# A change to a kernel

A Trainium2 kernel in raw Bass. Each change is traced through the code before it is run; then its result is given, and at the end why.

## The inputs

From the reference program:

~~~python
kernel_name = 'mk_vit_tower_d1_tok_img256_r4_03af98'
~~~

The reference program's inputs, by name, type and shape:

~~~text
x: float32 [4, 1, 1024, 64]
L0_tok_d_gamma_batched: float32 [1024, 1024]
L0_tok_Wq: float32 [64, 64]
L0_tok_bq: float32 [64]
L0_tok_Wk: float32 [64, 64]
L0_tok_bk: float32 [64]
L0_tok_Wv: float32 [64, 64]
L0_tok_bv: float32 [64]
L0_tok_Wo: float32 [64, 64]
L0_tok_bo: float32 [64]
L0_tok_prelu_a: float32 []
L0_attn_qkv_w: float32 [64, 192]
L0_attn_qkv_b: float32 [192]
L0_attn_proj_w: float32 [64, 64]
L0_attn_proj_b: float32 [64]
L0_attn_rpb_table: float32 [127, 8]
L0_ffn_gamma: float32 [64]
L0_ffn_beta: float32 [64]
L0_ffn_Wr: float32 [64, 8]
L0_ffn_br: float32 [8]
L0_ffn_W1: float32 [8, 64, 128]
L0_ffn_b1: float32 [8, 128]
L0_ffn_W2: float32 [8, 128, 64]
L0_ffn_b2: float32 [8, 64]
~~~

## The kernel

This version passes the check below. Parts that the changes do not touch are left out, as marked.

~~~python
import math
import numpy as np
import concourse.bass as bass
from concourse import mybir
from contextlib import ExitStack
def vit_tower_kernel(nc, x_t, gamma_t, tok_pack, aug_pack, up_pack, wide_pack, b2_rows, rpb_rev, out):
    fp32 = mybir.dt.float32
    bf16 = mybir.dt.bfloat16
    ALU = mybir.AluOpType
    ACT = mybir.ActivationFunctionType
    AX = mybir.AxisListType.X
    P = 128
    D, N_ALL = x_t.shape
    T = gamma_t.shape[0]
    B = N_ALL // T
    NT = T // P
    HALF = T // 2
# ... lines 18 to 20 left out
    PARTS = 3
    E = b2_rows.shape[0] // PARTS
    HID = wide_pack.shape[0]
    TERMS = 6
    ROWS = TERMS * DH
    UPPER = P // 2
    MAXROWS = ROWS + PARTS
    RING = 4
    VC = 32
# ... lines 30 to 37 left out
    PHASES = (slice(0, 1), slice(1, B - 1), slice(B - 1, B))
# ... lines 39 to 41 left out
    v_scratch = nc.dram_tensor("v_padded", [G, P, NT * VC], fp32).ap()
    o_scratch = nc.dram_tensor("outputs", [G, VC, T], fp32).ap()
    r_scratch = nc.dram_tensor("inverse_sums", [G, T], fp32).ap()
    m_scratch = nc.dram_tensor("maxima", [2, P * VC], bf16).ap()
    f_scratch = nc.dram_tensor("bias_parts", [G, PARTS, FW], bf16).ap()
    out_v = out.rearrange("(n p) d -> p n d", p=P)
    ctx = ExitStack()
    with ctx:
        def sb(name, shape, dt):
            return ctx.enter_context(nc.sbuf_tensor(name, shape, dt))
        def sem(name):
            return ctx.enter_context(nc.semaphore(name))
        gamma_sb = sb("gamma_sb", [P, NT, T], fp32)
# ... lines 55 to 63 left out
        bv_b = sb("bv_b", [D, 2, P], fp32)
        qkv_w = sb("qkv_w", [P, 3 * D], fp32)
        qkv_b = sb("qkv_b", [1, 3 * D], fp32)
# ... lines 67 to 73 stand in the diff
        alpha = wide_w[:, E * D + D:E * D + D + 1]
        proj_s = wide_w[:, E * D + D + 1:E * D + 2 * D + 1]
        proj_b, gam_c, bet_c = (wide_w[:, E * D + 2 * D + i:E * D + 2 * D + i + 1] for i in (1, 2, 3))
        br_b = wide_w[:, E * D + 2 * D + 4:E * D + 2 * D + 4 + E]
        b1_s = wide_w[:, E * D + 2 * D + 4 + E:E * D + 2 * D + 4 + 2 * E]
        proj_diag = sb("proj_diag", [D, D], fp32)
        ones_f = sb("ones_f", [D, P], fp32)
        proj_bb = sb("proj_bb", [P, D], fp32)
        b2_r = sb("b2_r", [P, D], fp32)
        b2_rest = sb("b2_rest", [P, D], fp32)
        b2_p = sb("b2_p", [P, PARTS, 2, D], bf16)
# ... lines 85 to 87 left out
        f_p = sb("f_p", [NH, PARTS, FW], bf16)
        ident = sb("ident", [P, P], fp32)
# ... lines 90 to 112 left out
        hn_t = sb("hn_t", [P, HALF], fp32)
# ... lines 114 to 117 left out
        v_pad = sb("v_pad", [P, NH, NT, VC], fp32)
        q_ring = sb("q_ring", [P, RING, T], bf16)
        k_ring = sb("k_ring", [P, RING, T], bf16)
        x_ring = sb("x_ring", [P, RING, PARTS, P], bf16)
        v_ring = sb("v_ring", [P, RING, NT, VC], fp32)
# ... lines 123 to 125 left out
        SQ = VC
        max_p = sb("max_p", [P, 2, SQ], bf16)
        max_t = sb("max_t", [P, 2, SQ], bf16)
        o_t = sb("o_t", [P, 2, 2 * P], fp32)
        sums = sb("sums", [P, B, D], fp32)
        inverse = sb("inverse", [P, B, D], fp32)
# ... lines 132 to 138 stand in the diff
        lg2 = sb("lg2", [P, B * NT, E], fp32)
        eq = sb("eq", [P, B * NT, E], fp32)
        hot1 = sb("hot1", [P, B * NT, E], fp32)
# ... lines 142 to 153 left out
        w_p = sb("w_p", [P, B, NT // 2, 2, UPPER], bf16)
# ... lines 155 to 157 left out
        ps = ctx.enter_context(nc.psum_tensor("ps", [P, 8, 512], fp32))
# ... lines 159 to 164 left out
        pool_seq = sem("pool_seq")
        dve_seq = sem("dve_seq")
        act_seq = sem("act_seq")
        consts_ready = sem("consts_ready")
# ... lines 169 to 172 left out
        pads_ready = sem("pads_ready")
        f_ready = sem("f_ready")
        b2_ready = sem("b2_ready")
# ... lines 176 to 207 left out
        qk_stored = [sem(f"qk_stored{i}") for i in range(PARTS)]
# ... lines 209 to 232 left out
        up_loaded = sem("up_loaded")
        proj_half = sem("proj_half")
        proj_done = sem("proj_done")
# ... lines 236 to 243 stand in the diff
        w_split = sem("w_split")
        w_turned = sem("w_turned")
        w_t_copied = sem("w_t_copied")
# ... lines 247 to 255 left out
        res_seq = sem("res_seq")
# ... lines 257 to 261 left out
        S1A, S2A, PVB = 0, 4, 7
        def key_bank(s, j):
# ... lines 264 to 271 stand in the diff
            return 7 if n == B - 1 else 5
        def up_bank(k):
# ... lines 274 to 276 left out
        def _(sp):
# ... lines 278 to 280 left out
            def load_x(b):
                cols = slice(T * b, T * (b + 1))
# ... lines 283 to 286 left out
            for i in range(NT // 2):
                sp.dma_start(gamma_sb[:, 2 * i:2 * i + 2, :], gamma_v[:, 2 * i:2 * i + 2, :]
# ... lines 289 to 294 left out
            for j in range(2):
                sp.dma_start(b2_r[UPPER * j:UPPER * j + PARTS * E, :], b2_rows).then_inc(small_loaded, 16)
            for b in range(2, B):
                load_x(b)
            sp.dma_start(up_w[:, 0:UPS + E], up_pack).then_inc(up_loaded, 16)
# ... lines 300 to 304 left out
            def load_operands(g, u):
                for j in range(2):
                    rows = slice(UPPER * j, UPPER * j + ROWS)
# ... lines 308 to 318 left out
            def send_max_rows(turned, par, u, between):
# ... lines 320 to 324 left out
                for j in range(2):
                    sp.dma_start(q_ring[UPPER * j + ROWS:UPPER * j + MAXROWS, u, HALF * j:HALF * (j + 1)],
                                 m_scratch[par, PARTS * HALF * j:PARTS * HALF * (j + 1)].rearrange(
                                     "(i n) -> i n", i=PARTS)).then_inc(max_rows[par][j], 16)
# ... lines 329 to 350 left out
            for b in range(B):
# ... lines 352 to 367 left out
                if b == 0:
# ... lines 369 to 372 left out
                    sp.wait_ge(pads_ready, 1)
# ... lines 374 to 415 left out
            for b in range(B):
                halves = 2 if b == B - 1 else 1
                rows = NT // halves
                for i in range(halves):
                    sp.wait_ge(out_ready, b + 1 + i)
                    cols = slice(NT // 2 // halves * i, NT // 2 // halves * (i + 1))
                    for j in range(2):
                        first = NT * b + NT // 2 * j
                        sp.dma_start(out_v[:, first + cols.start:first + cols.stop, :],
# ... lines 425 to 429 left out
        def _(pool):
# ... lines 431 to 435 left out
            gp = nc.gpsimd
            def ones_where(m, base, pattern, mult):
                return gp.affine_select(out=m, in_=m, compare_op=ALU.not_equal, fill=1.0, base=base,
                                        pattern=pattern, channel_multiplier=mult)
            after(gp.memset(ident[:, :], 0.0))
            ones_where(ident[:, :], 0, [[-1, P]], 1).then_inc(ident_ready, 1)
            for m, value in ((f_diff[:, :], 0.0), (b2_p[:, :, :, :], 0.0),
                             (k_ring[UPPER // 2:UPPER, :, :], 1.0), (k_ring[UPPER + UPPER // 2:P, :, :], 1.0)):
# ... lines 444 to 450 stand in the diff
            pool.wait_ge(pads_ready, 1)
            for m in (ident_b[:, :], pick[:, :, :]):
                after(gp.memset(m, 0.0))
            after(ones_where(ident_b[:, :], 0, [[-1, P]], 1))
            after(ones_where(flip_b[:, :], 1 - P, [[1, P]], 1))
            for j in range(2):
                for i in range(PARTS):
                    after(ones_where(pick[:, :, :], -UPPER * j - E * i, [[-1, E], [0, HID]], 1))
            gp.memset(ones_done[:, :], 0.0).then_inc(consts_ready, 1)
            pool.wait_ge(wide_loaded, 16)
            pool.wait_ge(ident_ready, 1)
            gp.tensor_scalar(proj_diag[:, :], ident[0:D, 0:D], proj_b[0:D, :], None, ALU.mult).then_inc(diag_ready, 1)
            pool.wait_ge(tables_ready, 1)
            def power(n):
                par = n % 2
                pool.wait_ge(vare_ready, n + 1)
                gp.tensor_tensor(rstd[:, par, :], vare[:, par, :], half_pow[:, :], ALU.pow).then_inc(rstd_ready, 1)
            for n in range(B):
                power(n)
            def bias_residual(b):
                h_b = h_all[:, NT * b:NT * (b + 1), :]
                pool.wait_ge(bias_kept, 1)
                pool.wait_ge(xc_ready, b + 1)
                gp.tensor_tensor(h_b, h_b, proj_bb[:, :].rearrange("p (m d) -> p m d", m=1).to_broadcast([P, NT, D]),
                                 ALU.add).then_inc(h_biased, 1)
            def split_maxima(g2, v):
# ... lines 477 to 481 left out
                def step(n, ins):
                    ins.then_inc(max_seq, 1)
                    pool.wait_ge(max_seq, k + n)
                p0, p1, p2 = (max_p[:, v, 0:PARTS * NT].rearrange("p (j i m) -> p j i m", j=2, i=PARTS)[:, :, i, :]
                              for i in range(PARTS))
                full, rest, zero = (m.rearrange("p (j c) -> p j c", j=2)
                                    for m in (nmax[:, v, :], max_rest[:, v, :], zeros[:, :]))
                step(1, gp.tensor_tensor(p0, full, zero, ALU.add))
                step(2, gp.tensor_tensor(rest, full, p0, ALU.subtract))
                step(3, gp.tensor_tensor(p1, rest, zero, ALU.add))
                gp.tensor_tensor(p2, rest, p1, ALU.subtract).then_inc(max_split, 1)
# ... lines 493 to 500 left out
            def scale_attention(b):
                pool.wait_ge(ao_loaded[b // (B - 1)], 4 * 16 * (1 if b == B - 1 else B - 1))
                gp.tensor_tensor(ao_all[:, b, :], ao_all[:, b, :], inv_all[:, b, :], ALU.mult).then_inc(ao_scaled, 1)
            def square_late(b):
# ... lines 505 to 507 left out
                gp.tensor_tensor(sq[:, :, :], xc[:, n % 2, :, :], xc[:, n % 2, :, :], ALU.mult).then_inc(sq_ready, 1)
# ... lines 509 to 524 left out
        def _(act):
            A = nc.scalar
            def square(n):
                act.wait_ge(xc_ready, n + 1)
                act.wait_ge(var_ready, n)
                A.activation(sq[:, :, :], xc[:, n % 2, :, :], ACT.Square).then_inc(sq_ready, 1)
            def flat(a, b, rows=P):
                return ps[0:rows, a:b, :].rearrange("p a n -> p (a n)")
            def leave_k(b):
# ... lines 534 to 536 left out
                A.activation(k_t[:, b % 2, :], flat(5, 7), ACT.Identity, bias=kq_b).then_inc(k_copied, 1)
            def leave_ret(n):
                act.wait_ge(tok_summed, (n + 1) * NT)
                act.wait_ge(y_turned, n)
                A.activation(ret_t[:, :], ps[:, 4, :], ACT.Copy).then_inc(ret_copied, 1)
            def leave_hn(n):
                act.wait_ge(hn_turned, n + 1)
                act.wait_ge(vv_done, n)
                A.activation(hn_t[:, :], ps[:, turn_bank(n), :], ACT.Copy).then_inc(hn_t_copied, 1)
            def high_part(n):
# ... lines 547 to 549 left out
                A.activation(qk_h[:, :], flat(5, 7), ACT.Identity, bias=qk_bias[:, 0:1]).then_inc(qk_h_ready, 1)
            def middle_part(n):
                act.wait_ge(qk_r_ready, n + 1)
                act.wait_ge(qk_stored[1], n * 2 * 16)
                A.activation(qk_m[:, :], qk_rest[:, :], ACT.Copy).then_inc(qk_m_ready, 1)
            def leave_vv(n):
                act.wait_ge(vv_done, n + 1)
                act.wait_ge(v_stored, n * 16)
                for j in range(2):
                    last = A.activation(
                        v_pad[:, :, NT // 2 * j:NT // 2 * (j + 1), 0:DH].rearrange("p h m c -> p m h c"),
                        ps[:, 5 + j, 0:HALF // 2].rearrange("p (m h c) -> p m h c", h=NH, c=DH), ACT.Copy)
                last.then_inc(v_pad_ready, 1)
            act.wait_ge(folded, 1)
            A.activation(w_fold[:, :], ps[:, 3, 0:P + 2 * DC + 1], ACT.Copy).then_inc(folded_copied, 1)
            leave_k(0)
            for b in range(B):
# ... lines 567 to 575 left out
                if b == 0:
                    act.wait_ge(bias_turned, 1)
                    act.wait_ge(tables_ready, 1)
                    A.activation(qk_bias[:, :], ps[:, 7, 0:1], ACT.Identity, scale=qk_scale[:, 0:1]).then_inc(bias_copied, 1)
# ... lines 580 to 585 stand in the diff
            leave_hn(B - 2)
            high_part(B - 2)
            square(B - 1)
# ... lines 589 to 594 left out
            def output_copy(it, g, u):
# ... lines 596 to 598 left out
                A.activation(o_t[:, v % 2, :], ps[:, PVB, 0:2 * P], ACT.Copy).then_inc(o_copied[v], 1)
            def attend_act(it, first, last):
                for u in range(RING):
                    g = it * RING + u
                    for s in range(NT):
                        for j in range(2):
# ... lines 605 to 607 left out
                            A.activation(probs[:, s % 4, HALF * j:HALF * (j + 1)], ps[:, key_bank(s, j), :],
                                         ACT.Exp).then_inc(exp_done[j], 1)
                        if s == 1 and not (first and u == 0):
                            output_copy(it, g, u)
                        if last and (u, s) == (RING - 1, NT - 2):
                            act.wait_ge(gap_ready, 1)
                            A.activation(e_gap[:, TILES[0]], gap[:, TILES[0]], ACT.Exp).then_inc(e_gap_ready, 1)
# ... lines 615 to 619 left out
            def gelu(k):
# ... lines 621 to 623 left out
                bank, e = up_bank(k), k % E
                A.activation(hid[:, k % 2, :], ps[:, bank:bank + 2, :].rearrange("p a n -> p (a n)"),
                             ACT.Gelu, bias=b1_s[:, e:e + 1]).then_inc(gelu_done, 1)
            def leave_ye(b):
                act.wait_ge(down_done, E * (b + 1))
                act.wait_ge(ffn_done, b)
                if b < B - 1:
                    A.activation(ye_t, ps[:, 6, :], ACT.Copy).then_inc(ye_copied, 1)
                    return
                for i in range(2):
                    cols = slice(HALF // 2 * i, HALF // 2 * (i + 1))
                    A.activation(ye_t[:, cols], ps[:, 6, cols], ACT.Copy).then_inc(ye_copied, 1)
# ... lines 636 to 645 stand in the diff
                act.wait_ge(w_turned, h + 1)
# ... lines 647 to 653 stand in the diff
                if k == 1:
                    act.wait_ge(pv_done[1], G * (NT // 4) + 1)
                gelu(k)
# ... lines 657 to 659 left out
            leave_ye(B - 1)
        @block.vector
        def _(dve):
            V = nc.vector
            def chain(counter, base):
                count = [0]
                def step(ins):
                    count[0] += 1
                    ins.then_inc(counter, 1)
                    dve.wait_ge(counter, base + count[0])
                return step
            V.memset(sq[:, :, :], 0.0).then_inc(warm_ready, 1)
            dve.wait_ge(tok_w_loaded, 2 * 16)
            V.tensor_copy(bv_b[:, 0, :], bv_c[0:D, :].to_broadcast([D, P])).then_inc(bv_spread, 1)
            V.tensor_copy(bv_b[:, 1, :], bk_c[0:D, :].to_broadcast([D, P])).then_inc(bv_spread, 1)
            V.memset(half_pow[:, :], -0.5)
            V.memset(zeros[:, :], 0.0)
            V.memset(qk_scale[0:D, :], SCALE)
# ... lines 678 to 701 stand in the diff
                par = n % 2
                step = chain(norm_seq, 2 * n)
                step(V.tensor_reduce(mean[:, par, :], src, AX, ALU.add))
                step(V.tensor_scalar(nmean[:, par, :], mean[:, par, :], -1.0 / D, None, ALU.mult))
                V.tensor_tensor(xc[:, par, :, :], src, over_d(nmean[:, par, :]), ALU.add).then_inc(xc_ready, 1)
            def norm_var(n):
                par = n % 2
                dve.wait_ge(sq_ready, n + 1)
                V.tensor_reduce(var[:, par, :], sq[:, :, :], AX, ALU.add).then_inc(var_ready, 1)
                dve.wait_ge(var_ready, n + 1)
                V.tensor_scalar(vare[:, par, :], var[:, par, :], 1.0 / D if n < B else (1.0 + EPS) / D,
                                EPS if n < B else EPS * EPS, ALU.mult, ALU.add).then_inc(vare_ready, 1)
            def norm_scale(n):
# ... lines 715 to 717 left out
                V.tensor_tensor(hn[:, par, :, :].rearrange("p (c j) d -> p j c d", j=2),
                                xc[:, par, :, :].rearrange("p (j c) d -> p j c d", j=2),
                                rstd[:, par, :].rearrange("p (j c o) -> p j c o", j=2, o=1
                                                          ).to_broadcast([P, 2, NT // 2, D]),
                                ALU.mult).then_inc(hn_ready, 1)
            def row_max(g, s, par):
                dve.wait_ge(s1_ready, g * NT + (s + 1))
                bank = S1A + 2 * (s % 2)
                V.tensor_reduce(nmax[:, par, s:s + 1], ps[:, bank:bank + 2, :].rearrange("p a n -> p (a n)"),
                                AX, ALU.max, negate=True).then_inc(s1_reduced[s % 2], 1)
            def turn_maxima(n, par, sent):
# ... lines 729 to 732 left out
                V.transpose(max_t[:, par, :], max_p[:, par, :]).then_inc(max_turned[par], 1)
# ... lines 734 to 745 left out
            def leave_v(b):
# ... lines 747 to 751 left out
                V.tensor_tensor(v_s[:, b % 2, :, :].rearrange("p (j c) d -> p j c d", j=2),
                                ps[:, v_bank(b):v_bank(b) + 2, 0:DC * NT // 2].rearrange("p j (c d) -> p j c d", d=DC),
                                vo_b.rearrange("p (a c d) -> p a c d", a=1, c=1).to_broadcast([P, 2, NT // 2, DC]),
                                ALU.add).then_inc(v_copied, 1)
            def activate(n):
# ... lines 757 to 760 left out
                bo_m = bo_b.rearrange("p (a b d) -> p a b d", a=1, b=1).to_broadcast([P, NT // 2, 2, D])
                V.tensor_tensor(y_s[:, :, :].rearrange("p (j c) d -> p c j d", j=2),
                                ps[:, 7, :].rearrange("p (c j d) -> p c j d", j=2, d=D), bo_m,
                                ALU.add).then_inc(y_read, 1)
# ... lines 765 to 767 left out
                V.scalar_tensor_tensor(out=h_n, in0=y_s[:, :, :], scalar=0.0, in1=neg_s[:, :, :],
                                       op0=ALU.max, op1=ALU.add).then_inc(h_ready, 1)
# ... lines 770 to 772 left out
            def rest_part(n):
                dve.wait_ge(qk_h_ready, n + 1)
                dve.wait_ge(qk_l_ready, n)
                V.scalar_tensor_tensor(out=qk_rest[:, :], in0=ps[:, 5:7, :].rearrange("p a n -> p (a n)"),
                                       scalar=qk_bias[:, 0:1], in1=qk_h[:, :], op0=ALU.add,
                                       op1=ALU.subtract).then_inc(qk_r_ready, 1)
            def low_part(n):
# ... lines 780 to 782 left out
                V.tensor_tensor(qk_l[:, :], qk_rest[:, :], qk_m[:, :], ALU.subtract).then_inc(qk_l_ready, 1)
            leave_v(0)
            for b in range(B):
# ... lines 786 to 792 stand in the diff
                        low_part(b - 2)
                    if b >= 1 and s == 4:
# ... lines 795 to 822 left out
                V.reciprocal(inverse[:, b, :], sums[:, b, :]).then_inc(sums_inverted, 1)
            def add_residual(b):
# ... lines 825 to 832 stand in the diff
            def variance(b):
                norm_var(B + b)
            def scale(b):
                norm_scale(B + b)
            def norm_affine(b):
                dve.wait_ge(xn_turned, b + 1)
                V.tensor_scalar(xf[:, b, :], ps[:, 1, :], gam_c, bet_c, ALU.mult, ALU.add).then_inc(xf_ready, 1)
            def attend_dve(it, first, last):
                for u in range(RING):
                    g = it * RING + u
                    for s in range(NT):
# ... lines 844 to 847 left out
                        if s == 0 and not (last and u == RING - 1):
                            turn_maxima(g + 1, (u + 1) % 2, None if first and u == 0 else
# ... lines 850 to 857 left out
            step = chain(route_seq, 0)
# ... lines 859 to 862 left out
            def over_e(m, h):
                return tiles(m, h).rearrange("p (m o) -> p m o", o=1).to_broadcast([P, TILES[h].stop - TILES[h].start, E])
            def find_top(logits, top, h):
                step(V.tensor_reduce(tiles(top, h), tiles_e(logits, h), AX, ALU.max))
                step(V.tensor_tensor(tiles_e(eq, h), tiles_e(logits, h), over_e(top, h), ALU.is_equal))
            def pick_first(hot, h):
# ... lines 869 to 887 stand in the diff
                pick_first(hot1, h)
            def second_top(h):
                step(V.scalar_tensor_tensor(out=tiles_e(lg2, h), in0=tiles_e(hot1, h), scalar=LOWEST,
                                            in1=tiles_e(lg, h), op0=ALU.mult, op1=ALU.add))
                find_top(lg2, top2, h)
            def second_choice(h):
                V.tensor_tensor(tiles(gap, h), tiles(top2, h), tiles(top1, h), ALU.subtract).then_inc(gap_ready, 1)
                pick_first(hot2, h)
            def two_weights(h):
                dve.wait_ge(e_gap_ready, h + 1)
                step(V.tensor_scalar(tiles(den, h), tiles(e_gap, h), 1.0, None, ALU.add))
                step(V.reciprocal(tiles(w_top1, h), tiles(den, h)))
                step(V.tensor_tensor(tiles(w_top2, h), tiles(w_top1, h), tiles(e_gap, h), ALU.mult))
            def all_weights(h):
                step(V.tensor_tensor(tiles_e(hot1, h), tiles_e(hot1, h), over_e(w_top1, h), ALU.mult))
                step(V.tensor_tensor(tiles_e(hot2, h), tiles_e(hot2, h), over_e(w_top2, h), ALU.mult))
                step(V.tensor_tensor(tiles_e(w_full, h), tiles_e(hot1, h), tiles_e(hot2, h), ALU.add))
            def route_parts(h):
                p0, p1, p2 = (w_p[:, PHASES[h], :, :, E * i:E * (i + 1)].rearrange("p b c j e -> p (b c j) e")
                              for i in range(PARTS))
                full, rest = tiles_e(w_full, h), tiles_e(w_rest, h)
                step(V.tensor_copy(p0, full))
                step(V.tensor_tensor(rest, full, p0, ALU.subtract))
                step(V.tensor_copy(p1, rest))
# ... lines 912 to 923 stand in the diff
                whole = b < B - 1
                cols = slice(0, NT // 2) if whole else slice(NT // 4 * half, NT // 4 * (half + 1))
                bank = 0 if half else 7
# ... lines 927 to 929 left out
                ye_v = ps[:, bank, P * cols.start:P * cols.stop].rearrange("p (c j d) -> p j c d", j=2, d=D)
                h_v, out_h = (m.rearrange("p (j c) d -> p j c d", j=2)[:, :, cols, :]
                              for m in (h_all[:, NT * b:NT * (b + 1), :], out_s[b % 2][:, :, :]))
# ... lines 933 to 941 stand in the diff
                if k >= 2:
                    dve.wait_ge(down_done, k - 1)
# ... lines 944 to 952 left out
        def _(pe):
            mm = nc.tensor.matmul
            def turn_four(dst_bank, src, done):
                for c in range(NT // 2):
                    last = nc.tensor.transpose(ps[:, dst_bank, P * c:P * (c + 1)], src[:, P * c:P * (c + 1)],
                                               ident[:, :])
                last.then_inc(done, 1)
            def turn(src, bank, done):
                for m in range(NT):
                    c = m % (NT // 2)
                    last = nc.tensor.transpose(ps[0:D, bank + m // (NT // 2), P * c:P * (c + 1)], src(m), ident[:, :])
# ... lines 964 to 981 left out
            mm(ps[:, 3, P + DC + D:P + 2 * DC], bv_b[:, 1, :], bq_c[0:D, :], start=True, stop=True).then_inc(folded, 1)
# ... lines 983 to 1006 left out
            def score(at):
# ... lines 1008 to 1014 left out
                for j in range(2):
                    rows = slice(D * j, D * (j + 1))
# ... lines 1017 to 1047 left out
            def project_qk(n):
# ... lines 1049 to 1053 left out
                for j in range(2):
                    rows = slice(D * j, D * (j + 1))
                    last = mm(ps[:, 5 + j, :], qkv_w[rows, 0:2 * D], hn_t[rows, :], start=True, stop=True)
                last.then_inc(qk_done, 1)
            def project_vv(n):
                pe.wait_ge(qk_r_ready, n + 1)
                for c in range(NT // 2):
                    for j in range(2):
                        rows = slice(D * j, D * (j + 1))
# ... lines 1063 to 1065 left out
            def turn_bias():
                pe.wait_ge(aug_loaded, 3 * 16)
                pe.wait_ge(pads_ready, 1)
# ... lines 1069 to 1071 left out
            def spread_bias():
# ... lines 1073 to 1075 left out
                mm(ps[:, 7, 2 * P:2 * P + D], av_b[:, :], proj_s[0:D, :], start=False, stop=True).then_inc(bias_spread, 1)
            def scores_by_query(g, s, u, j):
                bank = S1A + 2 * (s % 2)
                rows = slice(UPPER * j, UPPER * j + ROWS)
# ... lines 1080 to 1084 left out
            def scores_lower(g, s, u):
                bank = S1A + 2 * (s % 2)
# ... lines 1087 to 1139 left out
            def scores_by_key(s, u, j):
                corner = s == NT - 1 and j == 0
                rows = slice(UPPER * j, UPPER * j + MAXROWS)
                last = mm(ps[:, key_bank(s, j), :], k_ring[rows, u, P * s:P * (s + 1)],
                          q_ring[rows, u, HALF * j:HALF * (j + 1)], start=True, stop=not corner)
                if corner:
                    for i in range(PARTS):
                        last = mm(ps[:, key_bank(s, j), 0:P], x_ring[:, u, i, :], flip_b[:, :], start=False,
                                  stop=(i == PARTS - 1))
                last.then_inc(s2_ready, 1)
            def values(it, g, m, u):
# ... lines 1151 to 1154 left out
                for j in range(4):
                    last = mm(ps[VC * j:VC * (j + 1), PVB, 0:2 * P], v_ring[:, u, m, :],
                              probs[:, m % 4, 2 * P * j:2 * P * (j + 1)], start=(m == 0), stop=(m == NT - 1))
                last.then_inc(pv_done[m % 4], 1)
            def project_attention(b):
                pe.wait_ge(ao_scaled, b + 1)
                if b == 0:
                    for i in range(2):
                        pe.wait_ge(s1_reduced[i], G * NT // 2)
                if 0 < b < B - 1:
# ... lines 1165 to 1178 stand in the diff
                pe.wait_ge(xf_ready, b)
                if b == B - 1:
                    pe.wait_ge(out_ready, 1)
                for c in range(NT // 2):
                    last = nc.tensor.transpose(ps[:, 7 if b == B - 1 else 1, P * c:P * (c + 1)],
                                               hn[:, b % 2, 2 * c:2 * c + 2, :].rearrange("p m d -> p (m d)"),
# ... lines 1185 to 1222 stand in the diff
                    ahead = not (last and u >= RING - 2)
                    start, end = first and u == 0, last and u == RING - 1
# ... lines 1225 to 1260 left out
                values(G // RING - 1, G - 1, m, RING - 1)
            def up(k):
# ... lines 1263 to 1269 stand in the diff
                if k >= 2:
                    pe.wait_ge(gelu_done, k - 1)
                if e == 0:
                    pe.wait_ge(xf_ready, b + 1)
                for j in range(2):
                    rows = slice(UPPER * j, UPPER * (j + 1))
                    last = mm(ps[:, bank + j, :], up_w[rows, HID * e:HID * (e + 1)], xf[rows, b, :],
                              start=True, stop=True)
                last.then_inc(up_done, 1)
            def spread(k):
# ... lines 1280 to 1282 left out
                if e == 0:
                    pe.wait_ge(w_t_copied, b + 1)
                for j in range(2):
                    rows = slice(UPPER * j, UPPER * (j + 1))
                    last = mm(ps[:, 4 + j, :], pick[rows, e, :], wt[rows, b, :], start=True, stop=True)
                last.then_inc(spread_done, 1)
            def down(k):
                b, e = k // E, k % E
                pe.wait_ge(hid_scaled, k + 1)
                if e == 0:
                    pe.wait_ge(ye_copied, b)
                    for i in range(PARTS):
                        mm(ps[:, 6, :], b2_p[:, i, :, :].rearrange("p j d -> p (j d)"), wt[:, b, :],
                           start=(i == 0), stop=False)
                for j in range(2):
                    last = mm(ps[D * j:D * (j + 1), 6, :], w2_s[:, e, :], hid_w[:, k % 2, HALF * j:HALF * (j + 1)],
                              start=False, stop=(e == E - 1))
                last.then_inc(down_done, 1)
            def finish(b):
                if b == 0:
                    pe.wait_ge(res_seq, B)
                if b == 1:
                    pe.wait_ge(lg_read, B)
                if b == 2:
                    pe.wait_ge(w_t_copied, B)
# ... lines 1308 to 1310 left out
                if b < B - 1:
                    turn_four(7, ye_t, ffn_done)
                    return
                for half in range(2):
                    pe.wait_ge(ye_copied, b + 1 + half)
                    for c in range(NT // 4 * half, NT // 4 * (half + 1)):
                        last = nc.tensor.transpose(ps[:, 0 if half else 7, P * c:P * (c + 1)], ye_t[:, P * c:P * (c + 1)],
                                                   ident[:, :])
                    last.then_inc(ffn_done, 1)
            pe.wait_ge(b2_ready, 2)
# ... lines 1321 to 1328 stand in the diff
                if k + 1 < UNITS:
                    up(k + 1)
# ... lines 1331 to 1337 left out
            finish(B - 1)
# ... lines 1339 to 1379 left out
~~~

## The check

Each version is built for the chip and then run in the instruction-level simulator with its race detector on. The run must end, and the outputs must be finite and agree with the reference within bounds. A version can fail by a data race, a semaphore race, a deadlock, NaN or inf, wrong values, a read of memory that it has not written, or a refusal by the build. The simulator fills memory that was never written with NaN and refuses most reads of bytes that still belong to an earlier tile. The race detector takes semaphore waits and drains, with what follows from them, as order. Queue order serves between TensorE's matmuls and transposes, except in the row-tile case below; on another engine it does not order a compute instruction's write after an earlier compute instruction's read, whatever the distance. It also counts as data races, when nothing orders them, two engines on one PSUM bank and 32-partition quadrant, reads included; two matmuls from different row tiles of one tiling mode into one bank and quadrant; and two Pool instructions in which different Q7 cores both read or both write the same 16 partitions, the cores being counted from each operand's start partition. A wait on an engine's compute instruction covers its earlier compute instructions. Most reads of SBUF or PSUM bytes last written under another tensor's name are refused, padding included.

## Change 1, to the kernel above

~~~diff
--- before.py
+++ after.py
@@ -67,7 +67,8 @@
         qk_bias = sb("qk_bias", [P, 1], fp32)
         av_b = sb("av_b", [D, P], fp32)
         UPS = E * HID
-        up_w = sb("up_w", [P, UPS + VC], fp32)
+        up_w = sb("up_w", [P, UPS + E], fp32)
+        wr_d = sb("wr_d", [P, 2 * E], fp32)
         wide_w = sb("wide_w", [P, wide_pack.shape[1]], fp32)
         w2_s = wide_w[:, 0:E * D].rearrange("p (e d) -> p e d", e=E)
         bo_b = wide_w[:, E * D:E * D + D]
@@ -132,7 +133,6 @@
         inv_all = x_rows[:, 0:B * HALF].rearrange("p (b q) -> p b q", b=B)
         ao_all = sb("ao_all", [P, B, HALF], fp32)
         xf = gamma_sb[:, 0:2, :].rearrange("p a t -> p (a t)").rearrange("p (b n) -> p b n", b=B)
-        lg_t = gamma_sb[:, 2, :].rearrange("p (k n) -> p k n", k=2)
         wt = gamma_sb[:, 3, :].bitcast(bf16).rearrange("p (b n) -> p b n", b=B)
         ye_t = gamma_sb[:, 4, 0:HALF]
         lg = sb("lg", [P, B * NT, E], fp32)
@@ -236,8 +236,7 @@
         xn_turned = sem("xn_turned")
         xf_ready = sem("xf_ready")
         routed = sem("routed")
-        lg_t_copied = sem("lg_t_copied")
-        lg_turned = sem("lg_turned")
+        wr_ready = sem("wr_ready")
         lg_read = sem("lg_read")
         gap_ready = sem("gap_ready")
         e_gap_ready = sem("e_gap_ready")
@@ -264,8 +263,6 @@
             return S2A + (2 if j else s % 2)
         Q_TERMS = (slice(0, 3), slice(3, 6, 2), slice(4, 5))
         K_TERMS = (slice(2, 5), slice(0, 6, 5), slice(1, 2))
-        def proj_bank(b):
-            return 2 if b < B - 1 else 7
         def v_bank(b):
             return 5 if b else 2
         def turn_bank(n):
@@ -444,7 +441,7 @@
                 after(gp.memset(m, value))
             after(gp.memset(v_pad[:, :, :, :], 0.0))
             after(gp.memset(v_pad[:, :, :, DH:DH + 1], 1.0))
-            for m, value in ((ones_f[:, :], 1.0), (max_p[:, :, :], 0.0), (up_w[:, UPS + E:], 0.0),
+            for m, value in ((ones_f[:, :], 1.0), (max_p[:, :, :], 0.0), (wr_d[:, :], 0.0),
                              (w_p[:, :, :, :, :], 0.0), (e_base[:, :], math.e)):
                 after(gp.memset(m, value))
             gp.memset(flip_b[:, :], 0.0).then_inc(pads_ready, 1)
@@ -580,6 +577,11 @@
                     A.activation(av_b[:, :], ps[0:D, 7, P:2 * P], ACT.Copy).then_inc(bias_copied, 1)
                     act.wait_ge(bias_spread, 1)
                     A.activation(proj_bb[:, :], ps[:, 7, 2 * P:2 * P + D], ACT.Copy).then_inc(bias_kept, 1)
+                    act.wait_ge(up_loaded, 16)
+                    act.wait_ge(pads_ready, 1)
+                    for j in range(2):
+                        rows = slice(UPPER * j, UPPER * (j + 1))
+                        A.activation(wr_d[rows, E * j:E * (j + 1)], up_w[rows, UPS:UPS + E], ACT.Copy).then_inc(wr_ready, 1)
                 if b >= 1:
                     square(b - 1)
             leave_ret(B - 1)
@@ -636,10 +638,6 @@
             def norm_copy(b):
                 act.wait_ge(xn_turned, b + 1)
                 A.activation(xf[:, b, :], ps[:, 7, :], ACT.Identity, scale=gam_c, bias=bet_c).then_inc(xf_ready, 1)
-            def logits_copy(b):
-                act.wait_ge(routed, b + 1)
-                act.wait_ge(lg_turned, 2)
-                A.activation(lg_t[0:UPPER, 0, :], ps[0:UPPER, 7, :], ACT.Copy).then_inc(lg_t_copied, 1)
             def weights_copy(h):
                 batches = PHASES[h]
                 n = batches.stop - batches.start
@@ -647,7 +645,7 @@
                 A.activation(wt[:, batches, :].rearrange("p b n -> p (b n)"), ps[:, 7, :].bitcast(bf16)[:, 0:n * HALF],
                              ACT.Copy).then_inc(w_t_copied, n)
             WITHIN = {E - 1: (weights_copy, 1), E + 1: (leave_ye, 0), E + 4: (norm_copy, B - 1),
-                      E + 6: (logits_copy, B - 1), 2 * E + 1: (leave_ye, 1), 2 * E + 5: (weights_copy, 2),
+                      2 * E + 1: (leave_ye, 1), 2 * E + 4: (weights_copy, 2),
                       3 * E + 1: (leave_ye, 2)}
             act.wait_ge(pv_done[0], G * (NT // 4) + 1)
             for k in range(UNITS):
@@ -678,24 +676,26 @@
             V.memset(qk_scale[D:P, :], 1.0).then_inc(tables_ready, 1)
             for e in range(E):
                 V.memset(rank[:, :, e:e + 1], float(E - e))
-            def small_tables():
+            step = chain(dve_seq, 0)
+            def bias_high():
                 dve.wait_ge(aug_loaded, 3 * 16)
                 V.tensor_scalar(qkv_w[:, 0:D], qkv_w[:, 0:D], SCALE, None, ALU.mult).then_inc(qk_scaled, 1)
                 dve.wait_ge(small_loaded, 3 * 16)
                 dve.wait_ge(pads_ready, 1)
-                step = chain(dve_seq, 0)
                 step(V.tensor_scalar(f_diff[:, P:P + RPB], rpb_s[:, :], rpb_s[:, 0:1], None, ALU.subtract))
+            def bias_middle():
                 step(V.tensor_copy(f_p[:, 0, :], f_diff[:, :]))
                 step(V.tensor_tensor(f_rest[:, :], f_diff[:, :], f_p[:, 0, :], ALU.subtract))
+            def bias_low():
                 step(V.tensor_copy(f_p[:, 1, :], f_rest[:, :]))
                 V.tensor_tensor(f_p[:, 2, :], f_rest[:, :], f_p[:, 1, :], ALU.subtract).then_inc(f_ready, 1)
-                for j in range(2):
-                    rows = slice(UPPER * j, UPPER * j + PARTS * E)
-                    p0, p1, p2 = (b2_p[rows, i, j, :] for i in range(PARTS))
-                    step(V.tensor_copy(p0, b2_r[rows, :]))
-                    step(V.tensor_tensor(b2_rest[rows, :], b2_r[rows, :], p0, ALU.subtract))
-                    step(V.tensor_copy(p1, b2_rest[rows, :]))
-                    V.tensor_tensor(p2, b2_rest[rows, :], p1, ALU.subtract).then_inc(b2_ready, 1)
+            def b2_parts(j):
+                rows = slice(UPPER * j, UPPER * j + PARTS * E)
+                p0, p1, p2 = (b2_p[rows, i, j, :] for i in range(PARTS))
+                step(V.tensor_copy(p0, b2_r[rows, :]))
+                step(V.tensor_tensor(b2_rest[rows, :], b2_r[rows, :], p0, ALU.subtract))
+                step(V.tensor_copy(p1, b2_rest[rows, :]))
+                V.tensor_tensor(p2, b2_rest[rows, :], p1, ALU.subtract).then_inc(b2_ready, 1)
             def over_d(m):
                 return m.rearrange("p (m o) -> p m o", o=1).to_broadcast([P, NT, D])
             def norm_center(src, n):
@@ -786,7 +786,13 @@
                 for s in range(NT):
                     gate(b, s)
                     if b == 0 and s == 5:
-                        small_tables()
+                        bias_high()
+                    if b == 0 and s == 6:
+                        bias_middle()
+                    if b == 1 and s == 0:
+                        bias_low()
+                    if b == 1 and s in (1, 2):
+                        b2_parts(s - 1)
                     if b >= 2 and s == 2:
                         rest_part(b - 2)
                     if b >= 2 and s == 3:
@@ -825,8 +831,12 @@
                 h_b = h_all[:, NT * b:NT * (b + 1), :]
                 dve.wait_ge(proj_done, b + 1)
                 dve.wait_ge(h_biased, b + 1)
-                V.tensor_tensor(h_b, h_b, ps[:, proj_bank(b), :].rearrange("p (m d) -> p m d", d=D),
-                                ALU.add).then_inc(res_seq, 1)
+                if b < B - 1:
+                    h_v = h_b.rearrange("p (j c) d -> p j c d", j=2)
+                    V.tensor_tensor(h_v, h_v, ps[:, 2:4, 0:HALF // 2].rearrange("p j (c d) -> p j c d", d=D),
+                                    ALU.add).then_inc(res_seq, 1)
+                else:
+                    V.tensor_tensor(h_b, h_b, ps[:, 7, :].rearrange("p (m d) -> p m d", d=D), ALU.add).then_inc(res_seq, 1)
             def center(b):
                 dve.wait_ge(res_seq, b + 1)
                 norm_center(h_all[:, NT * b:NT * (b + 1), :], B + b)
@@ -869,19 +879,11 @@
                 step(V.tensor_tensor(tiles_e(eq, h), tiles_e(eq, h), tiles_e(rank, h), ALU.mult))
                 step(V.tensor_reduce(tiles(rk, h), tiles_e(eq, h), AX, ALU.max))
                 step(V.tensor_tensor(tiles_e(hot, h), tiles_e(rank, h), over_e(rk, h), ALU.is_equal))
-            def logits_copy(h):
-                rows, bank = (slice(0, P), 3) if h else (slice(0, UPPER), 0)
-                dve.wait_ge(routed, 1 + 2 * h)
-                V.tensor_copy(lg_t[rows, h, :], ps[rows, bank, :]).then_inc(lg_t_copied, 1)
-            def logits_bias(h):
-                first, n = PHASES[h].start, PHASES[h].stop - PHASES[h].start
-                dve.wait_ge(lg_turned, h + 1)
-                for b in range(first, first + n):
-                    lg_v = ps[:, (0, 1, 7)[h], 0:2 * P * n].rearrange(
-                        "p (c t x) -> p c t x", t=2 * n, x=VC)[:, :, 2 * (b - first):2 * (b - first) + 2, 0:E]
-                    br_v = br_b.rearrange("p (c t e) -> p c t e", c=1, t=1).to_broadcast([P, NT // 2, 2, E])
-                    V.tensor_tensor(lg[:, NT * b:NT * (b + 1), :].rearrange("p (c t) e -> p c t e", t=2), lg_v, br_v,
-                                    ALU.add).then_inc(lg_read, 1)
+            def logits_bias(b):
+                dve.wait_ge(routed, b + 1)
+                V.tensor_tensor(lg[:, NT * b:NT * (b + 1), :],
+                                ps[:, 7 if b == B - 1 else 0, D * b:D * (b + 1)].rearrange("p (m e) -> p m e", e=E),
+                                br_b.rearrange("p (o e) -> p o e", o=1).to_broadcast([P, NT, E]), ALU.add).then_inc(lg_read, 1)
             def first_choice(h):
                 dve.wait_ge(lg_read, PHASES[h].stop)
                 find_top(lg, top1, h)
@@ -912,12 +914,12 @@
                 V.tensor_tensor(p2, rest, p1, ALU.subtract).then_inc(w_split, 1)
             def weights_copy(b):
                 dve.wait_ge(w_turned, 1)
-                V.tensor_copy(wt[:, b, :], ps[:, 0, :].bitcast(bf16)[:, 0:HALF]).then_inc(w_t_copied, 1)
+                V.tensor_copy(wt[:, b, :], ps[:, 1, :].bitcast(bf16)[:, 0:HALF]).then_inc(w_t_copied, 1)
             for stage, arg in ((add_residual, 0), (center, 0), (add_residual, 1), (center, 1), (variance, 0),
                                (add_residual, 2), (scale, 0), (variance, 1), (norm_affine, 0), (center, 2),
-                               (scale, 1), (logits_copy, 0), (variance, 2), (norm_affine, 1), (logits_bias, 0),
-                               (first_choice, 0), (scale, 2), (second_top, 0), (norm_affine, 2), (second_choice, 0),
-                               (logits_copy, 1), (two_weights, 0), (all_weights, 0), (route_parts, 0), (logits_bias, 1),
+                               (scale, 1), (logits_bias, 0), (variance, 2), (norm_affine, 1), (first_choice, 0),
+                               (scale, 2), (logits_bias, 1), (second_top, 0), (norm_affine, 2), (second_choice, 0),
+                               (logits_bias, 2), (two_weights, 0), (all_weights, 0), (route_parts, 0),
                                (weights_copy, 0), (first_choice, 1), (second_top, 1)):
                 stage(arg)
             def residual(b, half):
@@ -933,9 +935,9 @@
                 V.tensor_tensor(out_h, ye_v, h_v, ALU.add).then_inc(out_ready, 1)
             WITHIN = {0: [(second_choice, 1)], 2: [(invert_sums, B - 1)], 4: [(two_weights, 1)], 5: [(all_weights, 1)],
                       6: [(route_parts, 1)], E: [(add_residual, B - 1), (center, B - 1)], E + 1: [(variance, B - 1)],
-                      E + 2: [(scale, B - 1)], E + 7: [(logits_bias, 2), (first_choice, 2)],
-                      E + 8: [(second_top, 2), (second_choice, 2)], 2 * E + 2: [(two_weights, 2), (all_weights, 2)],
-                      2 * E + 3: [(route_parts, 2)]}
+                      E + 2: [(scale, B - 1)], E + 6: [(logits_bias, B - 1), (first_choice, 2)],
+                      E + 7: [(second_top, 2), (second_choice, 2)], 2 * E + 1: [(two_weights, 2), (all_weights, 2)],
+                      2 * E + 2: [(route_parts, 2)]}
             for k in range(UNITS):
                 dve.wait_ge(gelu_done, k + 1)
                 dve.wait_ge(spread_done, k + 1)
@@ -1165,14 +1167,21 @@
                     pe.wait_ge(res_seq, b)
                 if b == B - 1:
                     pe.wait_ge(w_t_copied, B - 1)
-                for j in range(2):
+                if b < B - 1:
                     for c in range(NT // 2):
-                        rows, m = slice(D * j, D * (j + 1)), NT // 2 * j + c
-                        last = mm(ps[:, proj_bank(b), D * m:D * (m + 1)], ao_all[rows, b, P * c:P * (c + 1)],
-                                  proj_s[rows, :], start=True, stop=True)
-                    if j == 0:
-                        last.then_inc(proj_half, 1)
-                        pe.wait_ge(proj_half, b + 1)
+                        for j in range(2):
+                            rows = slice(D * j, D * (j + 1))
+                            last = mm(ps[:, 2 + j, D * c:D * (c + 1)], ao_all[rows, b, P * c:P * (c + 1)],
+                                      proj_s[rows, :], start=True, stop=True)
+                else:
+                    for j in range(2):
+                        for c in range(NT // 2):
+                            rows, m = slice(D * j, D * (j + 1)), NT // 2 * j + c
+                            last = mm(ps[:, 7, D * m:D * (m + 1)], ao_all[rows, b, P * c:P * (c + 1)],
+                                      proj_s[rows, :], start=True, stop=True)
+                        if j == 0:
+                            last.then_inc(proj_half, 1)
+                            pe.wait_ge(proj_half, 1)
                 last.then_inc(proj_done, 1)
             def turn_norm(b):
                 pe.wait_ge(hn_ready, B + b + 1)
@@ -1185,38 +1194,30 @@
                                                ident[:, :])
                 last.then_inc(xn_turned, 1)
             def logits(b):
-                pe.wait_ge(up_loaded, 16)
+                pe.wait_ge(wr_ready, 2)
                 pe.wait_ge(xf_ready, b + 1)
-                bank = (0, 3, 3, 7)[b]
-                for j in range(2):
-                    t, rows = j + (2 if b == 2 else 0), slice(UPPER * j, UPPER * (j + 1))
-                    last = mm(ps[VC * t:VC * (t + 1), bank, :], up_w[rows, UPS:UPS + VC], xf[rows, b, :],
+                if b < B - 1:
+                    pe.wait_ge(lg_read, b)
+                for c in range(NT // 2):
+                    first = D * b + 2 * E * c
+                    last = mm(ps[:, 7 if b == B - 1 else 0, first:first + 2 * E], xf[:, b, P * c:P * (c + 1)], wr_d[:, :],
                               start=True, stop=True)
                 last.then_inc(routed, 1)
-            def turn_logits(h):
-                pe.wait_ge(lg_t_copied, 1 + h)
-                if h == 1:
-                    pe.wait_ge(xf_ready, B - 1)
-                    turn_four(1, lg_t[:, 1, :], lg_turned)
-                    return
-                for c in range(NT // 2):
-                    last = nc.tensor.transpose(ps[:, 7 if h else 0, 2 * VC * c:2 * VC * (c + 1)],
-                                               lg_t[0:UPPER, 0, P * c:P * (c + 1)], ident[0:UPPER, 0:UPPER])
-                last.then_inc(lg_turned, 1)
             def turn_weights(h):
                 pe.wait_ge(w_split, h + 1)
+                if h == 0:
+                    pe.wait_ge(xf_ready, B - 1)
                 if h == 2:
                     pe.wait_ge(out_ready, 2)
                 for b in range(PHASES[h].start, PHASES[h].stop):
                     for c in range(NT // 2):
                         first = HALF * (b - PHASES[h].start) + P * c
-                        last = nc.tensor.transpose(ps[:, 7 if h else 0, :].bitcast(bf16)[:, first:first + P],
+                        last = nc.tensor.transpose(ps[:, 7 if h else 1, :].bitcast(bf16)[:, first:first + P],
                                                    w_p[:, b, c, :, :].rearrange("p j x -> p (j x)"), ident_b[:, :])
                 last.then_inc(w_turned, 1)
             WITHIN = {(2, 1): [(project_attention, 0)], (2, 2): [(project_attention, 1)],
                       (2, 4): [(project_attention, 2)], (2, 6): [(turn_norm, 0)], (3, 0): [(logits, 0)],
-                      (3, 1): [(turn_norm, 1)], (3, 2): [(turn_logits, 0)], (3, 3): [(turn_norm, 2), (logits, 1)],
-                      (3, 5): [(logits, 2)], (3, 7): [(turn_logits, 1)]}
+                      (3, 1): [(turn_norm, 1)], (3, 2): [(logits, 1)], (3, 3): [(turn_norm, 2)], (3, 4): [(logits, 2)]}
             def attend_pe(it, first, last):
                 for u in range(RING):
                     g = it * RING + u
@@ -1263,7 +1264,6 @@
                 b, e, bank = k // E, k % E, up_bank(k)
                 if k == 0:
                     pe.wait_ge(res_seq, B - 1)
-                    pe.wait_ge(lg_t_copied, 2)
                 if k == 1:
                     pe.wait_ge(w_t_copied, 1)
                     pe.wait_ge(lg_read, B - 1)
@@ -1321,8 +1321,8 @@
             for j in range(2):
                 pe.wait_ge(exp_done[j], G * NT + 1)
             WITHIN = {E - 1: (turn_weights, 1), E: (project_attention, B - 1), E + 1: (finish, 0),
-                      E + 4: (turn_norm, B - 1), E + 5: (logits, B - 1), E + 7: (turn_logits, 2),
-                      2 * E + 1: (finish, 1), 2 * E + 4: (turn_weights, 2), 3 * E + 1: (finish, 2)}
+                      E + 4: (turn_norm, B - 1), E + 5: (logits, B - 1), 2 * E + 1: (finish, 1),
+                      2 * E + 3: (turn_weights, 2), 3 * E + 1: (finish, 2)}
             up(0)
             turn_weights(0)
             for k in range(UNITS):
~~~

### Trace

1. Hunks in diff order.
 - `up_w` shrinks from `UPS + VC` to `UPS + E` columns, and `wr_d` [P, 2E] fp32 is new.
 - `lg_t` (gamma_sb slot 2), `lg_t_copied`, `lg_turned` and `proj_bank` go. `wr_ready` arrives.
 - Pool clears `wr_d` in place of the `up_w` tail.
 - ACT at b == 0 copies router weights into two blocks of `wr_d`.
 - ACT `logits_copy` goes, and ACT `weights_copy` 2 moves from 2E+5 to 2E+4.
 - DVE `small_tables` is split over (b, s) = (0,5), (0,6), (1,0), (1,1), (1,2).
 - `add_residual` reads banks 2 and 3 for b < B-1, and bank 7 for the last batch.
 - `logits_bias` becomes one per batch, from bank 0 or 7. DVE `weights_copy` reads bank 1. The stage list and DVE slots change.
 - PE: `project_attention` uses banks 2/3. `logits` is four full-K matmuls. `turn_logits` goes. `turn_weights(0)` uses bank 1. `up(0)` loses a wait, and slots change.

2. Sizes. `first = D*b + 2*E*c` with four values of c must fill D. With two D-row halves on 128 partitions, D = 64, so E = 8. The bank-7 view gives NT*D = 512, so NT = 8, T = 1024 and HALF = 512. Three PHASES and the bank tuple `(0, 3, 3, 7)` give B = 4. SBUF per partition falls by 96 bytes and rises by 64.

3. `wr_d`: who writes it before PE reads? Pool clears it through `after(...)` before `flip_b` raises `pads_ready`. ACT waits `pads_ready` 1 and `up_loaded` 16, then copies rows 0-63 to columns 0-7 and rows 64-127 to columns 8-15. Each copy raises `wr_ready`, and PE waits 2. The off-diagonal blocks hold zeros. The `up_w` DMA covers exactly `0:UPS + E`, the whole new tensor, so nothing unwritten remains.

4. Can the ACT wait on `up_loaded` hang? SP issues that DMA in its prologue, ahead of its per-batch loop. The printed prologue lines show no wait on ACT; the inside of `load_x` is partly left out. `up` formerly relied on the `up_loaded` wait in `logits` on PE. Now PE waits `wr_ready` 2, raised by ACT after its own `up_loaded` wait, so the order follows.

5. Logit layout. `turn_norm` puts hn slot 2c+j on partitions 64j..64j+63, columns 128c onward. The matmul `xf[:, b, P*c:P*(c+1)]` against `wr_d` gives, per token, columns 16c + 8j + e, that is slot 2c+j. The read `(m e)` with m = 2c+j writes lg slot 2c+j. The old code wrote `(c t)` with t = j, the same slot. Operands are K = 128, M = 128, N = 16 in fp32, which is legal.

6. Projection layout. Bank 2+j, columns 64c, holds slot 4j+c. `h_b.rearrange("p (j c) d -> p j c d", j=2)` pairs the same slot, and c stops at 256 columns = HALF//2. The DVE add has one PSUM input. The output overwrites in0 with an identical pattern.

7. Row tiles. Is dropping the mid-way `proj_half` wait safe? Rows 0-63 write only bank 2 and rows 64-127 only bank 3, so the two row tiles never meet in a bank. For b = 3 both write bank 7, and `pe.wait_ge(proj_half, 1)` matches the single increment now made. `proj_done` sits on the last matmul; the Trainium skill's TensorE page says matmuls complete in program order, so it covers both banks.

8. Bank 3 is new to the projection. Batch 0 waits both `s1_reduced` counts at G*NT//2, covering all row_max reads of banks 0-3. `ahead` is false for u >= 2 in the last pass. Batches 1 and 2 wait `res_seq` b, raised by the DVE read of both banks.

9. Does `up(0)` lack a guard without `lg_t_copied` 2? The body of `up_bank` is left out. The printed waits at k = 1 are `w_t_copied` 1 and `lg_read` 3, and at k = 0 `res_seq` 3. If k = 0 takes banks 2/3, `res_seq` 3 covers their last reader. Banks 0/1 at k = 1 have readers `logits_bias(2)` (`lg_read` 3) and `weights_copy(0)` (`w_t_copied` 1). This agrees with the old waits: projection in bank 2, logit copies in bank 3.

10. Bank 0 and bank 1 during (3, s). logits(0) follows the drained scores. logits(1) waits `lg_read` 1 and logits(2) waits 2, so PE never writes beside the DVE read. Bank 1 holds turn_norm 0..2, each after `xf_ready` b. `turn_weights(0)` waits `xf_ready` 3, after norm_affine(2) has read it.

11. Deadlock over those slots.
 - PE logits(0) needs norm_affine(0), early in the DVE list. turn_norm(1) needs scale(1), ahead of logits_bias(0).
 - logits(1) needs norm_affine(1) and `lg_read` 1. turn_norm(2) needs scale(2), ahead of logits_bias(1). logits(2) needs norm_affine(2) and `lg_read` 2, both ahead of logits_bias(2).
 - ACT stops at (3,6) for `gap_ready` 1. second_choice(0) needs turn_norm(2) at (3,3) and nothing later. two_weights(0) then finds `e_gap_ready`, and logits_bias(2) before it needs only (3,4). No cycle.

12. Bank 7 in the tail.
 - turn_weights(1), then `w_t_copied` 3, gates project_attention(3). `res_seq` 4 gates finish(0). `out_ready` 1 gates turn_norm(3).
 - ACT reads it and raises `xf_ready` 4, gating logits(3), which writes columns 192-255. logits_bias(3) reads `D*3:D*4` of bank 7, the same columns.
 - `lg_read` 4 gates finish(1), `out_ready` 2 gates turn_weights(2), and `w_t_copied` 4 gates finish(2). Every handover has its wait.

13. Shifted slots. route_parts(2) is DVE 18, turn_weights(2) PE 19, ACT copy 20: each one unit earlier, with unchanged distances. Could `out_ready` 2 at PE 19 arrive too late? finish(1) is at PE 17, but the unit at which DVE runs residual(1) is left out, as is the slot of the third gap exponential awaited at DVE 17. No printed line shows a cycle; both remain open.

14. `small_tables` split. `step = chain(dve_seq, 0)` is later rebound to `chain(route_seq, 0)` in the same scope. Do the bias functions pick up the wrong counter? They are called in the batch loop, which stands before the rebinding, so they increment `dve_seq`. `norm_center` assigns its own local `step`. The total is still 4 + 6 = 10. f_rest is written in bias_middle under `step`, so bias_low reads it after a wait. The `small_loaded` and `pads_ready` waits in bias_high precede every b2 read and write on the same queue.

15. `f_ready` now comes at (1,0). Its waiter is left out. DVE reaches (1,0) with inputs whose printed loads precede SP's batch loop. `b2_ready` 2 is awaited by PE only after attention.

16. Weighing. Layouts, counts and bank handovers close. The riskiest new access is the projection into bank 3 with later reuse by `up(0)`; `pe.wait_ge(res_seq, B - 1)` closes it. The remaining doubt is a cycle in the unprinted slots of step 13. The forecast is a pass.

Verdict before the run: it passes the check (chance of passing: 84 in 100).

### Result

The version passed the check. It also gave the right result on a Trainium2 chip.

## Why change 1 passed

A near version failed with a data race:

~~~text
RaceCondition: Serialization hazard (Pool instruction with Q7 core 4 writing SBUF partitions 64-79 then Pool instruction with Q7 core 0 writing SBUF partitions 64-79): the earlier instruction is Pool instruction #30 and engine Pool is only synchronized with Pool instructions through #29 when the current instruction issues; two Q7 cores both reading, or both writing, the same 16 SBUF partitions at the same time can corrupt data and hang the Pool engine (seen on trn2 hardware). Make the Pool engine wait for the earlier instruction's completion before it issues the current one.
Earlier instruction:
[cut]
~~~

From that version to this one:

~~~diff
--- before.py
+++ after.py
@@ -458,8 +458,4 @@
             pool.wait_ge(ident_ready, 1)
             gp.tensor_scalar(proj_diag[:, :], ident[0:D, 0:D], proj_b[0:D, :], None, ALU.mult).then_inc(diag_ready, 1)
-            pool.wait_ge(up_loaded, 16)
-            for j in range(2):
-                rows = slice(UPPER * j, UPPER * (j + 1))
-                gp.tensor_copy(wr_d[rows, E * j:E * (j + 1)], up_w[rows, UPS:UPS + E]).then_inc(wr_ready, 1)
             pool.wait_ge(tables_ready, 1)
             def power(n):
@@ -582,4 +578,9 @@
                     act.wait_ge(bias_spread, 1)
                     A.activation(proj_bb[:, :], ps[:, 7, 2 * P:2 * P + D], ACT.Copy).then_inc(bias_kept, 1)
+                    act.wait_ge(up_loaded, 16)
+                    act.wait_ge(pads_ready, 1)
+                    for j in range(2):
+                        rows = slice(UPPER * j, UPPER * (j + 1))
+                        A.activation(wr_d[rows, E * j:E * (j + 1)], up_w[rows, UPS:UPS + E], ACT.Copy).then_inc(wr_ready, 1)
                 if b >= 1:
                     square(b - 1)
~~~

The fill of `wr_d` was the easiest place to break. Here ACT does it: `A.activation(wr_d[rows, E * j:E * (j + 1)], up_w[rows, UPS:UPS + E], ACT.Copy)`, after `act.wait_ge(up_loaded, 16)` and `act.wait_ge(pads_ready, 1)`. The second wait orders the copies after Pool's clear. PE then needs `pe.wait_ge(wr_ready, 2)`.

The near version did the same two copies with `gp.tensor_copy`. The j = 1 copy starts at partition 64. Q7 cores are counted from the operand's start partition, so core 0 writes partitions 64-79 there, while an earlier start-0 instruction over all partitions uses core 4 for them. The message says this: #30 has core 4 on 64-79, and Pool had synchronized only through #29. It does not name the pair. The later one is the j = 1 copy: core 0 on partitions 64-79 means a start at partition 64, and no other printed Pool write starts there. #30 is likely `gp.memset(ones_done[:, :], 0.0)`, whose `consts_ready` increment Pool is not seen to await. Different buffers do not help, because the rule concerns the partitions; `up_loaded` tracks a DMA, not the memset.

The rule comes from the check and the message. Moving both copies to ACT removes the start-64 Pool write. The remaining Pool writes starting off 0 in the printed lines, the `k_ring` memsets, go through `after(gp.memset(m, value))` (body left out).

The trace in hindsight. Step 3 decided the new buffer: it closed the clear, the two ACT copies and the PE wait. The trace did not consider how Pool's cores map to partitions, the reason the engine of these copies matters, and step 16 ranked bank 3 as the riskiest access instead. Step 9 rested on the left-out `up_bank`, step 4 partly on the left-out inside of `load_x`, step 13 on unprinted slots, and step 15 on an unprinted waiter of `f_ready`. The pass settles that these produced no deadlock or reported race, and the chip run gave the right result.

To carry over. When a Pool compute instruction is added on a partition range that starts above 0, compare its Q7 core map with that of each earlier Pool instruction not yet awaited, even on other buffers; moving the copy to ACT avoids that overlap but still needs a wait on Pool's clear.
